# A change to a kernel

A Trainium2 kernel in raw Bass. Each change is traced through the code before it is run; then its result is given, and at the end why.

## The inputs

From the reference program:

~~~python
kernel_name = 'mk_adaln_ffn_d1_seqx_r8_1f7107'
~~~

The reference program's inputs, by name, type and shape:

~~~text
x: float32 [32, 32, 256]
itok_B_1_198: int32 [32]
L0_cond_weights: float32 [200, 32, 32]
L0_ffn_gate_w: float32 [256, 8]
L0_ffn_w1: float32 [8, 256, 1024]
L0_ffn_b1: float32 [8, 1024]
L0_ffn_w2: float32 [8, 1024, 256]
L0_ffn_b2: float32 [8, 256]
L0_ffn_wd: float32 [8, 256, 32]
L0_ffn_wu: float32 [8, 32, 256]
L0_ffn_sw1: float32 [256, 1024]
L0_ffn_sb1: float32 [1024]
L0_ffn_sw2: float32 [1024, 256]
L0_ffn_sb2: float32 [256]
L0_ffn_swd: float32 [256, 32]
L0_ffn_swu: float32 [32, 256]
~~~

## The kernel

This version passes the check below. Parts that the changes do not touch are left out, as marked.

~~~python
from contextlib import ExitStack
import concourse.bass as bass
from concourse import mybir
F32 = mybir.dt.float32
F32R = mybir.dt.float32r
BF16 = mybir.dt.bfloat16
I32 = mybir.dt.int32
U32 = mybir.dt.uint32
ALU = mybir.AluOpType
ACT = mybir.ActivationFunctionType
AX_X = mybir.AxisListType.X
P = 128
B, C, D = 32, 32, 256
T = B * C
NT = T // P
SPT = P // C
E, K = 8, 2
H = 4 * D
RANK = 32
CAP = int(T * 1.25 / E)
SLOTS = K * CAP
SHARED_SCALE = 0.2
KD = D // P
NF = H // P
HT = NF + 1
HALF = T // 2
HTILES = HALF // P
QUARTER = HALF // 2
QTILES = QUARTER // P
EARLY = HTILES + QTILES
LAST = E + 2
ROW = D + 4
VALUES = 5
ST = (SLOTS + P - 1) // P
ST_ROWS = [min(P, SLOTS - s * P) for s in range(ST)]
LEAST = K * T // E
TILES = [ST] * (E - 1) + [LEAST // P]
SCATTERS = sum(TILES)
CHUNKS = 4
WIDE = 2
FC = H // CHUNKS
FT = NF // CHUNKS
FEW = 2 * P + P // 4
STEP = P // 8
COUNT_AT = 4
MAP_AT = 2
TOKENS_AFTER = (3, 4, 5, 6)
ROWS_FROM = E // 2
STEPS_AT = (2, 4)
SIZES = [FEW - STEP * sum(r >= s for s in STEPS_AT) for r in range(E)]
WARM_UP = 4
WARM_ON = 20
TURN_D = C // 2
ON_ACT, ON_POOL = (3, 2), (1, 0)
OUT_OF_REACH = -1.0e30
PAST_END = float(1 << 20)
N_BIAS1, N_SBIAS1 = E * NF, NF
N_BIAS = N_BIAS1 + N_SBIAS1
LOW = 3 * RANK
LOW_GATE = LOW + 2 * E
def build(nc, x, itok, cond_w, gate_w, w1, b1, w2, b2, wd, wu, sw1, sb1, sw2, sb2, swd, swu, out, slot_rows, cond_rows):
    with ExitStack() as ctx:
        def sb(name, shape, dt=F32):
            return ctx.enter_context(nc.sbuf_tensor(name, shape, dt))
        def bank(name):
            return ctx.enter_context(nc.psum_tensor(name, [P, 512], F32))
        def sem(name):
            return ctx.enter_context(nc.semaphore(name))
# ... lines 69 to 73 left out
        before = sb("before", [P, P], BF16)
# ... lines 75 to 125 left out
        empty_row = sb("empty_row", [P, D])
        warm_act = sb("warm_act", [P, 1])
        x_in = sb("x_in", [P, NT, D])
        cond_g = sb("cond_g", [B, C * C])
        cond_diag = sb("cond_diag", [P, NT, P])
        token_row = sb("token_row", [P, NT, D])
        base = sb("base", [P, NT, D])
# ... lines 133 to 135 left out
        xs_h = sb("xs_h", [P, KD, SLOTS], F32R)
        xs_l = sb("xs_l", [P, KD, SLOTS], F32R)
# ... lines 138 to 144 left out
        wd_raw = sb("wd_raw", [P, KD, RANK])
        w2_raw = sb("w2_raw", [P, NF, D])
        wu_raw = sb("wu_raw", [P, D])
        w1_h = [sb(f"w1_h{i}", [P, KD, H], F32R) for i in range(2)]
        w1_l = [sb(f"w1_l{i}", [P, KD, H], F32R) for i in range(2)]
        wd_h = [sb(f"wd_h{i}", [P, KD, 3, RANK], F32R) for i in range(2)]
        wd_l = [sb(f"wd_l{i}", [P, KD, 3, RANK], F32R) for i in range(2)]
        w2_h = [sb(f"w2_h{i}", [P, NF, D], F32R) for i in range(2)]
        w2_l = [sb(f"w2_l{i}", [P, NF, D], F32R) for i in range(2)]
        wu_s = [sb(f"wu_s{i}", [P, D], F32R) for i in range(2)]
        gelu_f = sb("gelu_f", [P, 3, HALF])
# ... lines 156 to 158 left out
        hid_h = sb("hid_h", [P, NF, HALF], F32R)
        hid_l = sb("hid_l", [P, NF, HALF], F32R)
        low_s = sb("low_s", [P, HALF], F32R)
        low_last = xct_h[:, 0, 0:QUARTER]
        itok_in = sem("itok_in")
        x_loaded = [sem(f"x_loaded{h}") for h in range(2)]
        gate_in = sem("gate_in")
# ... lines 166 to 194 left out
        low_ready = sem("low_ready")
# ... lines 196 to 218 left out
        wd_hi = sem("wd_hi")
        wd_lo = sem("wd_lo")
        w2_hi = sem("w2_hi")
        w2_lo = sem("w2_lo")
        wu_hi = sem("wu_hi")
        wu_lo = sem("wu_lo")
        hid_made = sem("hid_made")
        hid_gelu = sem("hid_gelu")
        hid_split = sem("hid_split")
        low_last_gelu = sem("low_last_gelu")
# ... lines 229 to 235 left out
        slots_turned = sem("slots_turned")
        slots_hi = sem("slots_hi")
        slots_lo = sem("slots_lo")
# ... lines 239 to 242 left out
        out_v = out[0:T, :].rearrange("(t p) f -> p t f", p=P)
        spare_v = out[T:T + SLOTS, :].rearrange("(p j) f -> p j f", p=64)
        cond_v = cond_w.rearrange("s c d -> s (c d)")
        cond_dc = cond_g[:, :].rearrange("b (c d) -> b d c", c=C)
        diag_v = cond_t.rearrange("c (d t g) -> c g t d", d=C, g=SPT)
        sw1_v = sw1.rearrange("(k p) f -> p k f", p=P)
        swd_v = swd.rearrange("(k p) r -> p k r", p=P)
# ... lines 250 to 253 left out
        w2_v = w2.rearrange("e (t p) f -> e p t f", p=P)
        wd_v = wd.rearrange("e (k p) r -> e p k r", p=P)
        def hid_count(u, j):
            return u * HT + (j + 1) - (1 if u == LAST else 0)
        def diag_part(h, g):
            t = slice(h * HTILES, (h + 1) * HTILES)
            return cond_diag[g * C:(g + 1) * C, t, g * C:g * C + TURN_D], diag_v[:, g, t, 0:TURN_D]
        def spread_part(h, g):
            t = slice(h * HTILES, (h + 1) * HTILES)
            spread = y_ps[1][0:C, :].rearrange("c (d t g) -> c g t d", t=NT, g=SPT)
            return cond_diag[g * C:(g + 1) * C, t, g * C + TURN_D:(g + 1) * C], spread[:, g, t, :]
        def hid_before(v):
            return v * HT
        def wd_pair(v, par):
            if v > 0:
                return wd_h[par][:, :, :, :], wd_l[par][:, :, :, :]
            return [w[:, :, 0:LOW].rearrange("p k (g r) -> p k g r", g=3) for w in (low_gate_h, low_gate_l)]
        def made_count(u, j):
            if u == 1 and j == 0:
                return 2
            return hid_count(u, j) + (1 if u == 0 and j > 0 else 0)
        def hid_banks(u):
            if u == 0:
                six = [hid_ps[2], y_ps[1], y_ps[0], hid_ps[0], hid_ps[1], turn_ps[1]]
                return six + six[:HT - len(six)]
            if u == 1:
                return [row_ps] + [hid_ps[j % 3] for j in range(1, HT)]
            return turn_ps + hid_ps + turn_ps[:1] + hid_ps
        def hid_bank(u, j):
            return hid_banks(u)[j]
        def held_by(u, j):
            tiles = [i for i in range(1 if u == LAST else 0, j) if hid_banks(u)[i] is hid_banks(u)[j]]
            return tiles[-1] if tiles else None
        token_bank = [hid_bank(0, j) for j in TOKENS_AFTER]
        rows_bank = [y_ps[0], y_ps[1], row_ps]
        def rows_tiles(e):
            return [ST - 1] * (TILES[e] == ST) + list(range(ST - 1))
        TURNED_AT = 2
        def y_before(v):
            return EARLY + sum(KD if e < ROWS_FROM else TILES[e] for e in range(v - 2))
# ... lines 294 to 312 left out
            def load_second(v):
                sp.wait_ge(w2_lo, v * CHUNKS)
                sp.dma_start(w2_raw[:, :, :], w2_v[at_rank[v]] if v <= E else sw2_v).then_inc(w2_in, 16)
# ... lines 316 to 356 left out
        def _(pool):
# ... lines 358 to 361 left out
            pool.memset(ones[:, :], 1.0).then_inc(consts, 1)
            pool.wait_ge(itok_in, 16)
            pool.indirect_dma_start(
                out=cond_g[:, :], out_offset=None, in_=cond_v,
                in_offset=bass.IndirectOffsetOnAxis(ap=itok_col[:, 0:1].bitcast(U32), axis=0)).then_inc(cond_in, 16)
            pool.memset(empty_row[:, :], 0.0).then_inc(empty_made, 1)
            pool.iota(rank_of[:, :, :], pattern=[[0, NT], [-1, E]], base=E, channel_multiplier=0,
                      allow_small_or_imprecise_dtypes=True).then_inc(consts, 1)
            pool.wait_ge(consts, 2)
            pool.affine_select(out=before[:, :], in_=ones[:, :], compare_op=ALU.is_gt, fill=0.0, base=0,
# ... lines 372 to 384 left out
            pool.iota(row_of[:, :, :], pattern=[[1, E], [0, E]], base=0, channel_multiplier=0,
                      allow_small_or_imprecise_dtypes=True).then_inc(consts, 1)
            pool.iota(col_of[:, :, :], pattern=[[0, E], [1, E]], base=0, channel_multiplier=0,
                      allow_small_or_imprecise_dtypes=True).then_inc(consts, 1)
            def wd_hi_part(v, par):
                if v >= 2:
                    pool.wait_ge(hid_made, hid_before(v))
                pool.wait_ge(wd_in, 16 * (v + 1))
                pool.tensor_copy(wd_pair(v, par)[0], wd_raw[:, :, :].unsqueeze(2).to_broadcast(
                    [P, KD, 3, RANK])).then_inc(wd_hi, 1)
            def wu_hi_part(v, par):
                if v >= 2:
                    pool.wait_ge(y_made, y_before(v))
                pool.wait_ge(wu_in, 64 * (v + 1))
                pool.tensor_copy(wu_s[par][:, :], wu_raw[:, :]).then_inc(wu_hi, 1)
            def gather(e, par):
                if e >= 2:
                    pool.wait_ge(slots_turned, (e - 1) * KD)
                for s in range(TILES[e]):
                    n = ST_ROWS[s]
                    pool.indirect_dma_start(
                        out=slot_in[par][0:n, s, :], out_offset=None, in_=x_rows,
                        in_offset=bass.IndirectOffsetOnAxis(ap=slot_src[0:n, e, s:s + 1].bitcast(U32),
                                                            axis=0)).then_inc(slots_in[par], 16)
# ... lines 409 to 434 left out
            def rank(ins):
                ranks[0] += 1
                ins.then_inc(ranking, 1)
                pool.wait_ge(ranking, ranks[0])
# ... lines 439 to 470 left out
            def period(e, par):
                if e + 2 < E:
                    gather(e + 2, par)
                if e + 2 <= E:
                    wd_hi_part(e + 2, par)
                wu_hi_part(e + 2, par)
                if e == 1:
                    pool.wait_ge(base_out, 48)
                    pool.wait_ge(spare_out, 16)
                if e > 0:
                    combine(e - 1, 1 - par)
# ... lines 482 to 485 left out
        def _(act):
# ... lines 487 to 489 left out
            def w1_chunk(v, par, c, n=1):
                if c == 0:
                    act.wait_ge(w1_in, 16 * (v + 1))
                cols = slice(c * FC, (c + n) * FC)
                act.activation(w1_h[par][:, :, cols], w1_raw[:, :, cols], ACT.Copy).then_inc(w1_hi, n)
            def w2_chunk(v, par, c, n=1):
                if c == 0:
                    act.wait_ge(w2_in, 16 * (v + 1))
                    if v >= 2:
                        act.wait_ge(y_made, y_before(v))
                rows = slice(c * FT, (c + n) * FT)
                act.activation(w2_h[par][:, rows, :], w2_raw[:, rows, :], ACT.Copy).then_inc(w2_hi, n)
# ... lines 502 to 512 left out
            def xct_hi_half(h):
                for k in range(KD):
                    act.wait_ge(xct_made, h * KD + k + 1)
                    src = hid_ps[k] if h == 0 else turn_ps[k]
                    act.activation(xct_h[:, k, h * HALF:(h + 1) * HALF], src[:, :], ACT.Copy).then_inc(xct_hi, 1)
            def copy_rows(b):
                act.wait_ge(rows_made, b + 1)
                act.activation(token_row[:, 2 * b:2 * b + 2, :],
                               token_bank[b][:, :].rearrange("p (t f) -> p t f", t=2), ACT.Copy).then_inc(rows_copied, 1)
            def keep_xct(h):
                for k in range(KD):
                    act.wait_ge(xct_lo, h * KD + k + 1)
                    src = hid_ps[k] if h == 0 else turn_ps[k]
                    act.activation(xct_f[:, k, h * HALF:(h + 1) * HALF], src[:, :], ACT.Copy).then_inc(xct_kept, 1)
# ... lines 527 to 531 left out
            def gelu_tile(u, j, n, bias):
                act.wait_ge(hid_made, made_count(u, j))
                if u == 1 and j == 0:
                    act.wait_ge(y_made, HTILES)
                if u == 0 and j < 3:
                    pass
                else:
                    act.wait_ge(hid_split, hid_count(u, j) - 3)
                src = hid_bank(u, j)
                if j == 0:
                    act.activation(gelu_f[2 * RANK:3 * RANK, 0, 0:n], src[2 * RANK:3 * RANK, 0:n], ACT.Gelu)
                    act.activation(low_s[0:LOW, 0:n], src[0:LOW, 0:n], ACT.Gelu).then_inc(hid_gelu, 1)
                else:
                    act.activation(gelu_f[:, j % 3, 0:n], src[:, 0:n], ACT.Gelu, bias=bias(j - 1))
                    act.activation(hid_h[:, j - 1, 0:n], src[:, 0:n], ACT.Gelu, bias=bias(j - 1)).then_inc(hid_gelu, 1)
            def slots_hi_part():
                for k in range(KD):
                    act.activation(xs_h[:, k, :], turn_ps[k][:, 0:SLOTS], ACT.Copy).then_inc(slots_hi, 1)
            shared_bias = lambda f: bias_t[:, N_BIAS1 + f:N_BIAS1 + f + 1]
            for j in range(HT):
# ... lines 552 to 574 left out
            for c in range(CHUNKS):
                w2_chunk(1, 1, c)
                if c == 0:
                    act.wait_ge(slots_turned, KD)
                    slots_hi_part()
            def period(e, par):
                act.wait_ge(bias_sorted, min(e, 1) + 1)
                for j in range(HT):
                    gelu_tile(e + 2, j, SLOTS, lambda f: bias_s[:, e, f:f + 1])
                for c in range(0, CHUNKS, WIDE):
                    w1_chunk(e + 2, par, c, WIDE)
                    if c == 0 and e < E - 1:
                        act.wait_ge(slots_turned, e * KD + 2 * KD)
                        slots_hi_part()
                for c in range(0, CHUNKS, WIDE):
                    w2_chunk(e + 2, par, c, WIDE)
                for m in range(KD if e < ROWS_FROM else 0):
                    act.wait_ge(y_made, y_before(e + 2) + (m + 1))
                    act.activation(y_t[:, m, :], y_ps[m][:, 0:SLOTS], ACT.Copy).then_inc(y_copied, 1)
            for e in range(E):
                period(e, e % 2)
# ... lines 596 to 600 left out
        def _(dve):
# ... lines 602 to 604 left out
            dve.memset(less_high[:, :], 0.0)
            dve.memset(low_s[LOW:P, :].bitcast(F32), 0.0).then_inc(low_ready, 1)
            dve.wait_ge(low_ready, 1)
            dve.memset(less_high[RANK:2 * RANK, :], -1.0)
            dve.memset(less_high[LOW:LOW + 1, :], -1.0)
            dve.memset(low_s[LOW:LOW + 2, :].bitcast(F32), 1.0).then_inc(low_ready, 1)
            def w1_chunk(c, par, v, n=1):
                dve.wait_ge(w1_hi, v * CHUNKS + c + n)
                cols = slice(c * FC, (c + n) * FC)
                dve.tensor_tensor(w1_l[par][:, :, cols], w1_raw[:, :, cols], w1_h[par][:, :, cols].bitcast(F32),
                                  ALU.subtract).then_inc(w1_lo, n)
            def w2_chunk(c, par, v, n=1):
                dve.wait_ge(w2_hi, v * CHUNKS + c + n)
                rows = slice(c * FT, (c + n) * FT)
                dve.tensor_tensor(w2_l[par][:, rows, :], w2_raw[:, rows, :], w2_h[par][:, rows, :].bitcast(F32),
                                  ALU.subtract).then_inc(w2_lo, n)
            def wd_part(par, v):
                dve.wait_ge(wd_hi, v + 1)
                hi, lo = wd_pair(v, par)
                dve.tensor_tensor(lo, wd_raw[:, :, :].unsqueeze(2).to_broadcast([P, KD, 3, RANK]), hi.bitcast(F32),
                                  ALU.subtract).then_inc(wd_lo, 1)
            def wu_part(par, v):
                dve.wait_ge(wu_hi, v + 1)
                dve.wait_ge(low_ready, 2)
                dve.scalar_tensor_tensor(out=wu_s[par][:, :], in0=wu_s[par][:, :].bitcast(F32), scalar=less_high[:, 0:1],
                                         in1=wu_raw[:, :], op0=ALU.mult, op1=ALU.add).then_inc(wu_lo, 1)
            def split_tile(u, j, n):
                dve.wait_ge(hid_gelu, hid_count(u, j))
                if j == 0:
                    lo = slice(2 * RANK, 3 * RANK)
                    dve.tensor_tensor(low_s[lo, 0:n], gelu_f[lo, 0, 0:n], low_s[lo, 0:n].bitcast(F32),
                                      ALU.subtract).then_inc(hid_split, 1)
                else:
                    dve.tensor_tensor(hid_l[:, j - 1, 0:n], gelu_f[:, j % 3, 0:n], hid_h[:, j - 1, 0:n].bitcast(F32),
                                      ALU.subtract).then_inc(hid_split, 1)
            dve.wait_ge(cond_in, 16)
            dve.transpose(cond_t[:, 0:TURN_D * B], cond_dc[:, 0:TURN_D, :]).then_inc(cond_turned, 1)
            dve.wait_ge(cond_spread, 1)
            for h in range(2):
# ... lines 644 to 651 left out
            def xct_lo_half(h):
                for k in range(KD):
                    dve.wait_ge(xct_hi, h * KD + k + 1)
                    src = hid_ps[k] if h == 0 else turn_ps[k]
                    cols = slice(h * HALF, (h + 1) * HALF)
                    dve.tensor_tensor(xct_l[:, k, cols], src[:, :], xct_h[:, k, cols].bitcast(F32),
                                      ALU.subtract).then_inc(xct_lo, 1)
            def copy_scores(h):
                dve.wait_ge(hid_made, made_count(h, 0))
                dve.tensor_copy(scores[:, h * HALF:(h + 1) * HALF], hid_bank(h, 0)[LOW:LOW_GATE, :]).then_inc(scores_copied, 1)
# ... lines 662 to 669 left out
            def step(ins):
                steps[0] += 1
                ins.then_inc(route, 1)
                dve.wait_ge(route, steps[0])
            def over_e(ap):
                return ap.unsqueeze(2).to_broadcast([P, NT, E])
# ... lines 676 to 690 left out
            def centre():
                dve.tensor_tensor(expd[:, :, 0:E], logits[:, :, :], over_e(top[0][:, :]), ALU.subtract)
                dve.tensor_tensor(expd[:, :, E], top[1][:, :], top[0][:, :], ALU.subtract).then_inc(centred, 1)
            def make_values():
                dve.wait_ge(expd_made, 1)
                step(dve.tensor_reduce(denom[:, :], expd[:, :, 0:E], AX_X, ALU.add))
                step(dve.reciprocal(weight[:, :, 0], denom[:, :]))
                step(dve.tensor_tensor(weight[:, :, 1], expd[:, :, E], weight[:, :, 0], ALU.mult))
                step(dve.tensor_copy(values[:, :, :, 2], weight[:, :, :]))
                step(dve.tensor_tensor(weight_rest[:, :, :], weight[:, :, :], values[:, :, :, 2], ALU.subtract))
                step(dve.tensor_copy(values[:, :, :, 3], weight_rest[:, :, :]))
                step(dve.tensor_tensor(values[:, :, :, 4], weight_rest[:, :, :], values[:, :, :, 3], ALU.subtract))
# ... lines 703 to 721 left out
            def compare_places(k):
                dve.tensor_tensor(at_place[:, :, k, :], place_of[:, :, k:k + 1].to_broadcast([P, NT, P]),
                                  place_number[:, :].unsqueeze(1).to_broadcast([P, NT, P]),
                                  ALU.is_equal).then_inc(at_place_made, 1)
# ... lines 726 to 750 left out
            def sort_biases(ranks):
                n = ranks.stop - ranks.start
                dve.tensor_tensor(picks[:, ranks, :, :], bias_t[:, 0:N_BIAS1].rearrange("p (e f) -> p f e", e=E).unsqueeze(
                    1).to_broadcast([P, n, NF, E]), has_rank[:, ranks, :].unsqueeze(2).to_broadcast([P, n, NF, E]),
                    ALU.mult).then_inc(bias_picked, 1)
                dve.wait_ge(bias_picked, 1 + (ranks.start > 0))
                dve.tensor_reduce(bias_s[:, ranks, :], picks[:, ranks, :, :], AX_X, ALU.add).then_inc(bias_sorted, 1)
# ... lines 758 to 775 left out
            def shared_row(t):
                dve.wait_ge(y_made, t + 1)
                dve.scalar_tensor_tensor(out=base[:, t, :], in0=y_ps[t % 2][:, 0:D], scalar=SHARED_SCALE,
                                         in1=x_in[:, t, :], op0=ALU.mult, op1=ALU.add).then_inc(base_done, 1)
            def slots_lo_part(e):
                for k in range(KD):
                    dve.wait_ge(slots_hi, e * KD + (k + 1))
                    dve.tensor_tensor(xs_l[:, k, :], turn_ps[k][:, 0:SLOTS], xs_h[:, k, :].bitcast(F32),
                                      ALU.subtract).then_inc(slots_lo, 1)
# ... lines 785 to 794 left out
            def weigh_made(e):
                dve.wait_ge(combined, e * (16 * ST))
                dve.wait_ge(slots_sided, 1)
                for i, s in enumerate(rows_tiles(e)):
                    n = ST_ROWS[s]
                    dve.wait_ge(y_made, y_before(e + 2) + (i + 1))
                    dve.tensor_scalar(y_row[0:n, s, :], rows_bank[s][0:n, 0:D], slot_w[0:n, e, s:s + 1], None,
                                      ALU.mult).then_inc(y_weighted, 1)
# ... lines 803 to 845 left out
            def low_of_last():
                dve.wait_ge(low_last_gelu, 1)
                lo = slice(2 * RANK, LOW)
                dve.tensor_tensor(low_last[lo, :], base[lo, NT - 1, :], low_last[lo, :].bitcast(F32),
                                  ALU.subtract).then_inc(low_last_made, 1)
                dve.memset(low_last[LOW:P, :].bitcast(F32), 0.0).then_inc(low_ready, 1)
                dve.wait_ge(low_ready, 3)
                dve.memset(low_last[LOW:LOW + 2, :].bitcast(F32), 1.0).then_inc(low_last_made, 1)
            def period(e, par, rows=True):
                for j in range(HT):
                    split_tile(e + 2, j, SLOTS)
                    if e == 0 and 1 <= j < CHUNKS - 1:
                        w2_chunk(j + 1, 1, 1)
                    if e == 1 and j == HT - 1:
                        low_of_last()
                    if rows and j == 3:
                        if e - 1 < ROWS_FROM:
                            weigh_rows(e - 1, 1 - par)
                        else:
                            weigh_made(e - 1)
                    if rows and j == 2:
                        w2_chunk(CHUNKS - WIDE, 1 - par, e + 1, WIDE)
                for c in range(0, CHUNKS, WIDE):
                    w1_chunk(c, par, e + 2, WIDE)
                    if c == 0:
                        if e + 2 <= E:
                            wd_part(par, e + 2)
                        wu_part(par, e + 2)
                        if e < E - 1:
                            slots_lo_part(e + 1)
                if e == 0:
                    sort_biases(slice(1, E))
                w2_chunk(0, par, e + 2, WIDE)
            period(0, 0, rows=False)
            for e in range(1, E):
                period(e, e % 2)
            def last_row(t):
                dve.wait_ge(y_made, y_before(LAST) + (t - EARLY + 1))
                dve.wait_ge(sums_back, 16)
                for cols in [slice(0, D)] if t < NT - 1 else [slice(k * P, (k + 1) * P) for k in range(KD)]:
                    dve.scalar_tensor_tensor(out=base[:, t, cols], in0=y_ps[t % 2][:, cols], scalar=SHARED_SCALE,
                                             in1=base[:, t, cols], op0=ALU.mult, op1=ALU.add).then_inc(base_done, 1)
# ... lines 888 to 895 left out
        def _(pe):
            def three(out_ap, l_h, l_l, r_h, r_l, start, stop):
                pe.matmul(out_ap, l_h, r_h, start=start, stop=False)
                pe.matmul(out_ap, l_h, r_l, start=False, stop=False)
                return pe.matmul(out_ap, l_l, r_h, start=False, stop=stop)
# ... lines 901 to 924 left out
            def make_rows(b):
                pe.wait_ge(xct_kept, 2 * KD)
                pe.wait_ge(hid_gelu, hid_count(0, TOKENS_AFTER[b]))
                for t in (2 * b, 2 * b + 1):
                    for k in range(KD):
                        ins = pe.transpose(token_bank[b][:, (t % 2) * D + k * P:(t % 2) * D + (k + 1) * P],
                                           xct_f[:, k, t * P:(t + 1) * P], ident[:, :])
                ins.then_inc(rows_made, 1)
            def gate_tokens():
                pe.wait_ge(scores_copied, 2)
                pe.wait_ge(xct_kept, 1)
                for t in range(NT):
                    ins = pe.transpose(turn_ps[0][:, t * 2 * E:(t + 1) * 2 * E], scores[:, t * P:(t + 1) * P],
                                       ident[0:2 * E, 0:2 * E])
                ins.then_inc(logits_made, 1)
# ... lines 940 to 950 left out
            def hidden(u, j, par, v, x_h, x_l, cols, n):
                if j > 0 and (j - 1) % FT == 0:
                    pe.wait_ge(w1_lo, v * CHUNKS + ((j - 1) // FT + 1))
                if j == 0:
                    pe.wait_ge(wd_lo, v + 1)
                if u < 2 and j == 0:
                    pe.wait_ge(gate_lo, 1)
                    pe.wait_ge(xct_lo, (u + 1) * KD)
                elif held_by(u, j) is not None:
                    pe.wait_ge(hid_gelu, hid_count(u, held_by(u, j)))
                elif u == 1:
                    pe.wait_ge(hid_gelu, hid_count(0, HT - 1))
                m = P if j > 0 else LOW if u > 1 else LOW_GATE
                dst = hid_bank(u, j)[0:m, 0:n]
                for k in range(KD):
                    if j == 0 and u < 2:
                        l_h, l_l = low_gate_h[:, k, :], low_gate_l[:, k, :]
                    elif j == 0:
                        l_h, l_l = (w[:, k, :, :].rearrange("p g r -> p (g r)") for w in (wd_h[par], wd_l[par]))
                    else:
                        l_h, l_l = (w[:, k, (j - 1) * P:j * P] for w in (w1_h[par], w1_l[par]))
                    ins = three(dst, l_h, l_l, x_h[:, k, cols], x_l[:, k, cols], k == 0, k == KD - 1)
                ins.then_inc(hid_made, 1)
            def shared_out(h, t, midway=lambda: None):
                n = h * HTILES + t
                if t == 0:
                    pe.wait_ge(wu_lo, 1)
                    pe.wait_ge(hid_split, h * HT + 1)
                if n >= 2:
                    pe.wait_ge(base_done, n - 1)
                elif n == 0:
                    pe.wait_ge(hid_gelu, hid_count(0, HT - 1))
                dst = y_ps[n % 2][:, 0:D]
                cols = slice(t * P, (t + 1) * P)
                pe.matmul(dst, low_s[:, cols], wu_s[0][:, :], start=True, stop=False)
                for f in range(NF):
                    if n == 0 and f % FT == 0:
                        pe.wait_ge(w2_lo, f // FT + 1)
                    if f == NF // 2:
                        midway()
                    if t == 0:
                        pe.wait_ge(hid_split, h * HT + (f + 2))
                    ins = three(dst, hid_h[:, f, cols], hid_l[:, f, cols], w2_h[0][:, f, :], w2_l[0][:, f, :],
                                False, f == NF - 1)
                ins.then_inc(y_made, 1)
            def expert_out(e, m, par, size):
                v = e + 1
                if m == 0:
                    pe.wait_ge(w2_lo, v * CHUNKS + CHUNKS)
                    pe.wait_ge(wu_lo, v + 1)
                    if e == 0:
                        pe.wait_ge(base_done, EARLY)
                    else:
                        pe.wait_ge(y_weighted, e * ST)
                dst = y_ps[m][:, 0:size]
                cols = slice(m * P, (m + 1) * P)
                pe.wait_ge(hid_split, hid_count(e + 2, 0))
                pe.matmul(dst, wu_s[par][:, cols], low_s[:, 0:size], start=True, stop=False)
                for f in range(NF):
                    if m == 0:
                        pe.wait_ge(hid_split, hid_count(e + 2, f + 1))
                    ins = three(dst, w2_h[par][:, f, cols], w2_l[par][:, f, cols], hid_h[:, f, 0:size],
                                hid_l[:, f, 0:size], False, f == NF - 1)
                ins.then_inc(y_made, 1)
            def rows_out(e, par, size):
                v = e + 1
                pe.wait_ge(w2_lo, v * CHUNKS + CHUNKS)
                pe.wait_ge(wu_lo, v + 1)
                pe.wait_ge(y_weighted, e * ST)
                pe.wait_ge(hid_split, hid_count(e + 2, 0))
                tiles = [s for s in rows_tiles(e) if size > s * P]
                for s in tiles:
                    n = min(P, size - s * P)
                    dst = rows_bank[s][0:n, 0:D]
                    cols = slice(s * P, s * P + n)
                    pe.matmul(dst, low_s[:, cols], wu_s[par][:, :], start=True, stop=False)
                    for f in range(NF):
                        if s == tiles[0]:
                            pe.wait_ge(hid_split, hid_count(e + 2, f + 1))
                        ins = three(dst, hid_h[:, f, cols], hid_l[:, f, cols], w2_h[par][:, f, :], w2_l[par][:, f, :],
                                    False, f == NF - 1)
                    ins.then_inc(y_made, 1 + (TILES[e] - len(tiles) if s == tiles[0] else 0))
            def turn_slots(e, par, tiles):
                pe.wait_ge(slots_in[par], 16 * sum(TILES[par:e + 1:2]))
                if e == 0:
                    pe.wait_ge(consts, 12)
                    pe.wait_ge(slots_sided, 1)
                else:
                    pe.wait_ge(slots_lo, e * KD)
                for k in range(KD):
                    if e > 0:
                        pe.wait_ge(hid_gelu, hid_count(e + 1, max(j for j in range(HT) if hid_bank(e + 1, j) is turn_ps[k])))
                    for s in range(tiles):
                        ins = pe.transpose(turn_ps[k][:, s * P:(s + 1) * P], slot_in[par][:, s, k * P:(k + 1) * P],
                                           ident[:, :])
                    ins.then_inc(slots_turned, 1)
            def turn_results(e):
                pe.wait_ge(y_copied, e * KD + 1)
                if e > 0:
                    pe.wait_ge(y_weighted, e * ST)
                for m in range(KD):
                    if m > 0:
                        pe.wait_ge(y_copied, e * KD + (m + 1))
                    for s in range(ST):
                        n = ST_ROWS[s]
                        dst = (y_ps[0][0:n, m * P:(m + 1) * P] if s == 0
                               else row_ps[0:n, (s - 1) * D + m * P:(s - 1) * D + (m + 1) * P])
                        ins = pe.transpose(dst, y_t[:, m, s * P:s * P + n], ident[:, :])
                        if m == KD - 1:
                            ins.then_inc(y_turned, 1)
# ... lines 1061 to 1096 left out
            def last_quarter():
                for j in range(1, HT):
                    hidden(LAST, j, 1, E + 1, xct_h, xct_l, slice(HALF + QUARTER, T), QUARTER)
                pe.wait_ge(w2_lo, (E + 2) * CHUNKS)
                pe.wait_ge(wu_lo, E + 2)
                pe.wait_ge(y_weighted, SCATTERS)
                pe.wait_ge(low_last_made, 2)
                for t in range(QTILES):
                    dst = y_ps[(EARLY + t) % 2][:, 0:D]
                    cols = slice(t * P, (t + 1) * P)
                    pe.matmul(dst, low_last[:, cols], wu_s[1][:, :], start=True, stop=False)
                    for f in range(NF):
                        if t == 0:
                            pe.wait_ge(hid_split, hid_count(LAST, f + 1))
                        ins = three(dst, hid_h[:, f, cols], hid_l[:, f, cols], w2_h[1][:, f, :], w2_l[1][:, f, :],
                                    False, f == NF - 1)
                    ins.then_inc(y_made, 1)
            def experts(sizes):
                for e, size in enumerate(sizes):
                    other = (e + 1) % 2
                    pe.wait_ge(slots_lo, (e + 1) * KD)
                    for j in range(HT):
                        hidden(e + 2, j, other, e + 1, xs_h, xs_l, slice(0, size), size)
                        if 0 < e <= ROWS_FROM and j == TURNED_AT:
                            turn_results(e - 1)
                    if e < E - 1:
                        turn_slots(e + 1, other, (sizes[e + 1] + P - 1) // P)
                    if e < ROWS_FROM:
                        for m in range(KD):
                            expert_out(e, m, other, size)
                    else:
                        rows_out(e, other, size)
                last_quarter()
            pe.wait_ge(used_known, 1)
            most = pe.value_load(most_used[0:1, 0:1], min_val=0, max_val=SLOTS)
# ... lines 1132 to 1135 left out
_INS = ["x", "itok_B_1_198", "L0_cond_weights", "L0_ffn_gate_w", "L0_ffn_w1", "L0_ffn_b1", "L0_ffn_w2", "L0_ffn_b2",
        "L0_ffn_wd", "L0_ffn_wu", "L0_ffn_sw1", "L0_ffn_sb1", "L0_ffn_sw2", "L0_ffn_sb2", "L0_ffn_swd", "L0_ffn_swu"]
def kernel(**inputs):
# ... lines 1139 to 1143 left out
    for name in _INS:
        a = np.ascontiguousarray(inputs[name])
        arrays[f"in_{name}"] = a
        args.append(nc.dram_tensor(f"in_{name}", a.shape, mybir.dt.from_np(a.dtype), kind="ExternalInput").ap())
    out = nc.dram_tensor("out_rows", (T + SLOTS, D), F32, kind="ExternalOutput").ap()
    slot_rows = nc.dram_tensor("slot_rows", (E * SLOTS, ROW), F32, kind="Internal").ap()
    cond_rows = nc.dram_tensor("cond_rows", (B, C * C), F32, kind="Internal").ap()
# ... lines 1151 to 1154 left out
~~~

## The check

Each version is built for the chip and then run in the instruction-level simulator with its race detector on. The run must end, and the outputs must be finite and agree with the reference within bounds. A version can fail by a data race, a semaphore race, a deadlock, NaN or inf, wrong values, a read of memory that it has not written, or a refusal by the build. The simulator fills memory that was never written with NaN and refuses most reads of bytes that still belong to an earlier tile.

## Change 1, to the kernel above

~~~diff
--- before.py
+++ after.py
@@ -44,6 +44,7 @@
 STEP = P // 8
 COUNT_AT = 4
 MAP_AT = 2
+LOW_MIDWAY = 2
 TOKENS_AFTER = (3, 4, 5, 6)
 ROWS_FROM = E // 2
 STEPS_AT = (2, 4)
@@ -126,7 +127,7 @@
         empty_row = sb("empty_row", [P, D])
         warm_act = sb("warm_act", [P, 1])
         x_in = sb("x_in", [P, NT, D])
-        cond_g = sb("cond_g", [B, C * C])
+        cond_g = sb("cond_g", [P, C * C])
         cond_diag = sb("cond_diag", [P, NT, P])
         token_row = sb("token_row", [P, NT, D])
         base = sb("base", [P, NT, D])
@@ -147,8 +148,7 @@
         wu_raw = sb("wu_raw", [P, D])
         w1_h = [sb(f"w1_h{i}", [P, KD, H], F32R) for i in range(2)]
         w1_l = [sb(f"w1_l{i}", [P, KD, H], F32R) for i in range(2)]
-        wd_h = [sb(f"wd_h{i}", [P, KD, 3, RANK], F32R) for i in range(2)]
-        wd_l = [sb(f"wd_l{i}", [P, KD, 3, RANK], F32R) for i in range(2)]
+        wd_s = [sb(f"wd_s{i}", [P, KD, 4, RANK], F32R) for i in range(2)]
         w2_h = [sb(f"w2_h{i}", [P, NF, D], F32R) for i in range(2)]
         w2_l = [sb(f"w2_l{i}", [P, NF, D], F32R) for i in range(2)]
         wu_s = [sb(f"wu_s{i}", [P, D], F32R) for i in range(2)]
@@ -159,6 +159,9 @@
         hid_h = sb("hid_h", [P, NF, HALF], F32R)
         hid_l = sb("hid_l", [P, NF, HALF], F32R)
         low_s = sb("low_s", [P, HALF], F32R)
+        low_b = sb("low_b", [P, SLOTS], F32R)
+        low_f = cond_g[0:2 * RANK, 0:SLOTS]
+        low_of = [low_b, low_s]
         low_last = xct_h[:, 0, 0:QUARTER]
         itok_in = sem("itok_in")
         x_loaded = [sem(f"x_loaded{h}") for h in range(2)]
@@ -222,6 +225,11 @@
         w2_lo = sem("w2_lo")
         wu_hi = sem("wu_hi")
         wu_lo = sem("wu_lo")
+        low_made = sem("low_made")
+        low_copied = sem("low_copied")
+        low_summed = sem("low_summed")
+        low_gelu = sem("low_gelu")
+        low_split = sem("low_split")
         hid_made = sem("hid_made")
         hid_gelu = sem("hid_gelu")
         hid_split = sem("hid_split")
@@ -243,7 +251,7 @@
         out_v = out[0:T, :].rearrange("(t p) f -> p t f", p=P)
         spare_v = out[T:T + SLOTS, :].rearrange("(p j) f -> p j f", p=64)
         cond_v = cond_w.rearrange("s c d -> s (c d)")
-        cond_dc = cond_g[:, :].rearrange("b (c d) -> b d c", c=C)
+        cond_dc = cond_g[0:B, :].rearrange("b (c d) -> b d c", c=C)
         diag_v = cond_t.rearrange("c (d t g) -> c g t d", d=C, g=SPT)
         sw1_v = sw1.rearrange("(k p) f -> p k f", p=P)
         swd_v = swd.rearrange("(k p) r -> p k r", p=P)
@@ -254,7 +262,7 @@
         w2_v = w2.rearrange("e (t p) f -> e p t f", p=P)
         wd_v = wd.rearrange("e (k p) r -> e p k r", p=P)
         def hid_count(u, j):
-            return u * HT + (j + 1) - (1 if u == LAST else 0)
+            return u * HT + (j + 1) if u < 2 else 2 * HT + (u - 2) * NF + j
         def diag_part(h, g):
             t = slice(h * HTILES, (h + 1) * HTILES)
             return cond_diag[g * C:(g + 1) * C, t, g * C:g * C + TURN_D], diag_v[:, g, t, 0:TURN_D]
@@ -262,12 +270,14 @@
             t = slice(h * HTILES, (h + 1) * HTILES)
             spread = y_ps[1][0:C, :].rearrange("c (d t g) -> c g t d", t=NT, g=SPT)
             return cond_diag[g * C:(g + 1) * C, t, g * C + TURN_D:(g + 1) * C], spread[:, g, t, :]
-        def hid_before(v):
-            return v * HT
         def wd_pair(v, par):
             if v > 0:
-                return wd_h[par][:, :, :, :], wd_l[par][:, :, :, :]
+                return wd_s[par][:, :, 0:2, :], wd_s[par][:, :, 2:4, :]
             return [w[:, :, 0:LOW].rearrange("p k (g r) -> p k g r", g=3) for w in (low_gate_h, low_gate_l)]
+        def wd_copies(v):
+            return wd_raw[:, :, :].unsqueeze(2).to_broadcast([P, KD, 2 if v > 0 else 3, RANK])
+        def gelu_at(u, j):
+            return gelu_f[:, (hid_count(u, j) - 1) % 3, :]
         def made_count(u, j):
             if u == 1 and j == 0:
                 return 2
@@ -282,7 +292,7 @@
         def hid_bank(u, j):
             return hid_banks(u)[j]
         def held_by(u, j):
-            tiles = [i for i in range(1 if u == LAST else 0, j) if hid_banks(u)[i] is hid_banks(u)[j]]
+            tiles = [i for i in range(1 if u > 1 else 0, j) if hid_banks(u)[i] is hid_banks(u)[j]]
             return tiles[-1] if tiles else None
         token_bank = [hid_bank(0, j) for j in TOKENS_AFTER]
         rows_bank = [y_ps[0], y_ps[1], row_ps]
@@ -362,7 +372,7 @@
             pool.memset(ones[:, :], 1.0).then_inc(consts, 1)
             pool.wait_ge(itok_in, 16)
             pool.indirect_dma_start(
-                out=cond_g[:, :], out_offset=None, in_=cond_v,
+                out=cond_g[0:B, :], out_offset=None, in_=cond_v,
                 in_offset=bass.IndirectOffsetOnAxis(ap=itok_col[:, 0:1].bitcast(U32), axis=0)).then_inc(cond_in, 16)
             pool.memset(empty_row[:, :], 0.0).then_inc(empty_made, 1)
             pool.iota(rank_of[:, :, :], pattern=[[0, NT], [-1, E]], base=E, channel_multiplier=0,
@@ -387,11 +397,10 @@
             pool.iota(col_of[:, :, :], pattern=[[0, E], [1, E]], base=0, channel_multiplier=0,
                       allow_small_or_imprecise_dtypes=True).then_inc(consts, 1)
             def wd_hi_part(v, par):
-                if v >= 2:
-                    pool.wait_ge(hid_made, hid_before(v))
+                if v > 2:
+                    pool.wait_ge(low_made, v - 2)
                 pool.wait_ge(wd_in, 16 * (v + 1))
-                pool.tensor_copy(wd_pair(v, par)[0], wd_raw[:, :, :].unsqueeze(2).to_broadcast(
-                    [P, KD, 3, RANK])).then_inc(wd_hi, 1)
+                pool.tensor_copy(wd_pair(v, par)[0], wd_copies(v)).then_inc(wd_hi, 1)
             def wu_hi_part(v, par):
                 if v >= 2:
                     pool.wait_ge(y_made, y_before(v))
@@ -542,8 +551,17 @@
                     act.activation(gelu_f[2 * RANK:3 * RANK, 0, 0:n], src[2 * RANK:3 * RANK, 0:n], ACT.Gelu)
                     act.activation(low_s[0:LOW, 0:n], src[0:LOW, 0:n], ACT.Gelu).then_inc(hid_gelu, 1)
                 else:
-                    act.activation(gelu_f[:, j % 3, 0:n], src[:, 0:n], ACT.Gelu, bias=bias(j - 1))
+                    act.activation(gelu_at(u, j)[:, 0:n], src[:, 0:n], ACT.Gelu, bias=bias(j - 1))
                     act.activation(hid_h[:, j - 1, 0:n], src[:, 0:n], ACT.Gelu, bias=bias(j - 1)).then_inc(hid_gelu, 1)
+            def low_copy(e):
+                act.wait_ge(low_made, e + 1)
+                if e > 0:
+                    act.wait_ge(low_split, e)
+                act.activation(low_f[:, :], hid_bank(e + 2, 0)[2 * RANK:4 * RANK, 0:SLOTS], ACT.Copy).then_inc(low_copied, 1)
+            def low_gelu_part(e):
+                act.wait_ge(low_summed, e + 1)
+                act.activation(low_of[e % 2][0:2 * RANK, 0:SLOTS], low_f[:, :], ACT.Gelu)
+                act.activation(low_f[0:RANK, :], low_f[0:RANK, :], ACT.Gelu).then_inc(low_gelu, 1)
             def slots_hi_part():
                 for k in range(KD):
                     act.activation(xs_h[:, k, :], turn_ps[k][:, 0:SLOTS], ACT.Copy).then_inc(slots_hi, 1)
@@ -579,15 +597,23 @@
                     slots_hi_part()
             def period(e, par):
                 act.wait_ge(bias_sorted, min(e, 1) + 1)
-                for j in range(HT):
+                if e == 0:
+                    low_copy(0)
+                for j in range(1, HT):
+                    if e == 0 and j == 2:
+                        low_gelu_part(0)
                     gelu_tile(e + 2, j, SLOTS, lambda f: bias_s[:, e, f:f + 1])
+                if e < E - 1:
+                    act.wait_ge(slots_turned, e * KD + 2 * KD)
+                    slots_hi_part()
                 for c in range(0, CHUNKS, WIDE):
                     w1_chunk(e + 2, par, c, WIDE)
-                    if c == 0 and e < E - 1:
-                        act.wait_ge(slots_turned, e * KD + 2 * KD)
-                        slots_hi_part()
-                for c in range(0, CHUNKS, WIDE):
-                    w2_chunk(e + 2, par, c, WIDE)
+                if e < E - 1:
+                    low_copy(e + 1)
+                w2_chunk(e + 2, par, 0, WIDE)
+                if e < E - 1:
+                    low_gelu_part(e + 1)
+                w2_chunk(e + 2, par, WIDE, WIDE)
                 for m in range(KD if e < ROWS_FROM else 0):
                     act.wait_ge(y_made, y_before(e + 2) + (m + 1))
                     act.activation(y_t[:, m, :], y_ps[m][:, 0:SLOTS], ACT.Copy).then_inc(y_copied, 1)
@@ -607,7 +633,10 @@
             dve.wait_ge(low_ready, 1)
             dve.memset(less_high[RANK:2 * RANK, :], -1.0)
             dve.memset(less_high[LOW:LOW + 1, :], -1.0)
+            dve.memset(low_b[LOW:P, :].bitcast(F32), 0.0).then_inc(low_ready, 1)
+            dve.wait_ge(low_ready, 2)
             dve.memset(low_s[LOW:LOW + 2, :].bitcast(F32), 1.0).then_inc(low_ready, 1)
+            dve.memset(low_b[LOW:LOW + 2, :].bitcast(F32), 1.0).then_inc(low_ready, 1)
             def w1_chunk(c, par, v, n=1):
                 dve.wait_ge(w1_hi, v * CHUNKS + c + n)
                 cols = slice(c * FC, (c + n) * FC)
@@ -621,11 +650,10 @@
             def wd_part(par, v):
                 dve.wait_ge(wd_hi, v + 1)
                 hi, lo = wd_pair(v, par)
-                dve.tensor_tensor(lo, wd_raw[:, :, :].unsqueeze(2).to_broadcast([P, KD, 3, RANK]), hi.bitcast(F32),
-                                  ALU.subtract).then_inc(wd_lo, 1)
+                dve.tensor_tensor(lo, wd_copies(v), hi.bitcast(F32), ALU.subtract).then_inc(wd_lo, 1)
             def wu_part(par, v):
                 dve.wait_ge(wu_hi, v + 1)
-                dve.wait_ge(low_ready, 2)
+                dve.wait_ge(low_ready, 4)
                 dve.scalar_tensor_tensor(out=wu_s[par][:, :], in0=wu_s[par][:, :].bitcast(F32), scalar=less_high[:, 0:1],
                                          in1=wu_raw[:, :], op0=ALU.mult, op1=ALU.add).then_inc(wu_lo, 1)
             def split_tile(u, j, n):
@@ -635,8 +663,17 @@
                     dve.tensor_tensor(low_s[lo, 0:n], gelu_f[lo, 0, 0:n], low_s[lo, 0:n].bitcast(F32),
                                       ALU.subtract).then_inc(hid_split, 1)
                 else:
-                    dve.tensor_tensor(hid_l[:, j - 1, 0:n], gelu_f[:, j % 3, 0:n], hid_h[:, j - 1, 0:n].bitcast(F32),
+                    dve.tensor_tensor(hid_l[:, j - 1, 0:n], gelu_at(u, j)[:, 0:n], hid_h[:, j - 1, 0:n].bitcast(F32),
                                       ALU.subtract).then_inc(hid_split, 1)
+            def low_sum(e):
+                dve.wait_ge(low_copied, e + 1)
+                dve.tensor_tensor(low_f[:, :], hid_bank(e + 2, 0)[0:2 * RANK, 0:SLOTS], low_f[:, :],
+                                  ALU.add).then_inc(low_summed, 1)
+            def low_lo(e):
+                dve.wait_ge(low_gelu, e + 1)
+                low = low_of[e % 2]
+                dve.tensor_tensor(low[2 * RANK:LOW, 0:SLOTS], low_f[0:RANK, :], low[0:RANK, 0:SLOTS].bitcast(F32),
+                                  ALU.subtract).then_inc(low_split, 1)
             dve.wait_ge(cond_in, 16)
             dve.transpose(cond_t[:, 0:TURN_D * B], cond_dc[:, 0:TURN_D, :]).then_inc(cond_turned, 1)
             dve.wait_ge(cond_spread, 1)
@@ -849,11 +886,15 @@
                 dve.tensor_tensor(low_last[lo, :], base[lo, NT - 1, :], low_last[lo, :].bitcast(F32),
                                   ALU.subtract).then_inc(low_last_made, 1)
                 dve.memset(low_last[LOW:P, :].bitcast(F32), 0.0).then_inc(low_ready, 1)
-                dve.wait_ge(low_ready, 3)
+                dve.wait_ge(low_ready, 5)
                 dve.memset(low_last[LOW:LOW + 2, :].bitcast(F32), 1.0).then_inc(low_last_made, 1)
             def period(e, par, rows=True):
-                for j in range(HT):
+                if e == 0:
+                    low_sum(0)
+                for j in range(1, HT):
                     split_tile(e + 2, j, SLOTS)
+                    if e == 0 and j == 1:
+                        low_lo(0)
                     if e == 0 and 1 <= j < CHUNKS - 1:
                         w2_chunk(j + 1, 1, 1)
                     if e == 1 and j == HT - 1:
@@ -865,17 +906,21 @@
                             weigh_made(e - 1)
                     if rows and j == 2:
                         w2_chunk(CHUNKS - WIDE, 1 - par, e + 1, WIDE)
+                if e < E - 1:
+                    slots_lo_part(e + 1)
                 for c in range(0, CHUNKS, WIDE):
                     w1_chunk(c, par, e + 2, WIDE)
                     if c == 0:
                         if e + 2 <= E:
                             wd_part(par, e + 2)
                         wu_part(par, e + 2)
-                        if e < E - 1:
-                            slots_lo_part(e + 1)
+                if e < E - 1:
+                    low_sum(e + 1)
                 if e == 0:
                     sort_biases(slice(1, E))
                 w2_chunk(0, par, e + 2, WIDE)
+                if e < E - 1:
+                    low_lo(e + 1)
             period(0, 0, rows=False)
             for e in range(1, E):
                 period(e, e % 2)
@@ -952,25 +997,34 @@
                 if j > 0 and (j - 1) % FT == 0:
                     pe.wait_ge(w1_lo, v * CHUNKS + ((j - 1) // FT + 1))
                 if j == 0:
-                    pe.wait_ge(wd_lo, v + 1)
-                if u < 2 and j == 0:
+                    pe.wait_ge(wd_lo, 1)
                     pe.wait_ge(gate_lo, 1)
                     pe.wait_ge(xct_lo, (u + 1) * KD)
                 elif held_by(u, j) is not None:
                     pe.wait_ge(hid_gelu, hid_count(u, held_by(u, j)))
                 elif u == 1:
                     pe.wait_ge(hid_gelu, hid_count(0, HT - 1))
-                m = P if j > 0 else LOW if u > 1 else LOW_GATE
+                elif 1 < u < LAST and hid_bank(u, j) is hid_bank(u, 0):
+                    pe.wait_ge(low_summed, u - 1)
+                m = P if j > 0 else LOW_GATE
                 dst = hid_bank(u, j)[0:m, 0:n]
                 for k in range(KD):
-                    if j == 0 and u < 2:
+                    if j == 0:
                         l_h, l_l = low_gate_h[:, k, :], low_gate_l[:, k, :]
-                    elif j == 0:
-                        l_h, l_l = (w[:, k, :, :].rearrange("p g r -> p (g r)") for w in (wd_h[par], wd_l[par]))
                     else:
                         l_h, l_l = (w[:, k, (j - 1) * P:j * P] for w in (w1_h[par], w1_l[par]))
                     ins = three(dst, l_h, l_l, x_h[:, k, cols], x_l[:, k, cols], k == 0, k == KD - 1)
                 ins.then_inc(hid_made, 1)
+            def low_tile(e, size):
+                par = (e + 1) % 2
+                pe.wait_ge(slots_lo, (e + 1) * KD)
+                pe.wait_ge(wd_lo, e + 2)
+                dst = hid_bank(e + 2, 0)[:, 0:size]
+                for k in range(KD):
+                    both = wd_s[par][:, k, :, :].rearrange("p g r -> p (g r)")
+                    pe.matmul(dst, both, xs_h[:, k, 0:size], start=(k == 0), stop=False)
+                    ins = pe.matmul(dst, both, xs_l[:, k, 0:size], start=False, stop=(k == KD - 1))
+                ins.then_inc(low_made, 1)
             def shared_out(h, t, midway=lambda: None):
                 n = h * HTILES + t
                 if t == 0:
@@ -993,7 +1047,7 @@
                     ins = three(dst, hid_h[:, f, cols], hid_l[:, f, cols], w2_h[0][:, f, :], w2_l[0][:, f, :],
                                 False, f == NF - 1)
                 ins.then_inc(y_made, 1)
-            def expert_out(e, m, par, size):
+            def expert_out(e, m, par, size, midway=lambda: None):
                 v = e + 1
                 if m == 0:
                     pe.wait_ge(w2_lo, v * CHUNKS + CHUNKS)
@@ -1004,27 +1058,31 @@
                         pe.wait_ge(y_weighted, e * ST)
                 dst = y_ps[m][:, 0:size]
                 cols = slice(m * P, (m + 1) * P)
-                pe.wait_ge(hid_split, hid_count(e + 2, 0))
-                pe.matmul(dst, wu_s[par][:, cols], low_s[:, 0:size], start=True, stop=False)
+                pe.wait_ge(low_split, e + 1)
+                pe.matmul(dst, wu_s[par][:, cols], low_of[e % 2][:, 0:size], start=True, stop=False)
                 for f in range(NF):
+                    if f == LOW_MIDWAY:
+                        midway()
                     if m == 0:
                         pe.wait_ge(hid_split, hid_count(e + 2, f + 1))
                     ins = three(dst, w2_h[par][:, f, cols], w2_l[par][:, f, cols], hid_h[:, f, 0:size],
                                 hid_l[:, f, 0:size], False, f == NF - 1)
                 ins.then_inc(y_made, 1)
-            def rows_out(e, par, size):
+            def rows_out(e, par, size, midway):
                 v = e + 1
                 pe.wait_ge(w2_lo, v * CHUNKS + CHUNKS)
                 pe.wait_ge(wu_lo, v + 1)
                 pe.wait_ge(y_weighted, e * ST)
-                pe.wait_ge(hid_split, hid_count(e + 2, 0))
+                pe.wait_ge(low_split, e + 1)
                 tiles = [s for s in rows_tiles(e) if size > s * P]
                 for s in tiles:
                     n = min(P, size - s * P)
                     dst = rows_bank[s][0:n, 0:D]
                     cols = slice(s * P, s * P + n)
-                    pe.matmul(dst, low_s[:, cols], wu_s[par][:, :], start=True, stop=False)
+                    pe.matmul(dst, low_of[e % 2][:, cols], wu_s[par][:, :], start=True, stop=False)
                     for f in range(NF):
+                        if s == tiles[-1] and f == LOW_MIDWAY:
+                            midway()
                         if s == tiles[0]:
                             pe.wait_ge(hid_split, hid_count(e + 2, f + 1))
                         ins = three(dst, hid_h[:, f, cols], hid_l[:, f, cols], w2_h[par][:, f, :], w2_l[par][:, f, :],
@@ -1114,18 +1172,20 @@
             def experts(sizes):
                 for e, size in enumerate(sizes):
                     other = (e + 1) % 2
-                    pe.wait_ge(slots_lo, (e + 1) * KD)
-                    for j in range(HT):
+                    if e == 0:
+                        low_tile(0, size)
+                    for j in range(1, HT):
                         hidden(e + 2, j, other, e + 1, xs_h, xs_l, slice(0, size), size)
                         if 0 < e <= ROWS_FROM and j == TURNED_AT:
                             turn_results(e - 1)
                     if e < E - 1:
                         turn_slots(e + 1, other, (sizes[e + 1] + P - 1) // P)
+                    ahead = (lambda: low_tile(e + 1, sizes[e + 1])) if e < E - 1 else (lambda: None)
                     if e < ROWS_FROM:
-                        for m in range(KD):
-                            expert_out(e, m, other, size)
+                        expert_out(e, 0, other, size)
+                        expert_out(e, 1, other, size, ahead)
                     else:
-                        rows_out(e, other, size)
+                        rows_out(e, other, size, ahead)
                 last_quarter()
             pe.wait_ge(used_known, 1)
             most = pe.value_load(most_used[0:1, 0:1], min_val=0, max_val=SLOTS)
~~~

### Trace

1. The diff, in order.
 - `LOW_MIDWAY = 2` is new. `cond_g` grows to 128 partitions; its gather and `cond_dc` now use `[0:B]`.
 - `wd_h`/`wd_l` become `wd_s[i]` [P,2,4,32]. `low_b` [P,320], `low_f` (a view of `cond_g`) and `low_of` are new, with five semaphores.
 - `hid_count`, `wd_pair`, `wd_copies`, `gelu_at` and `held_by` change.
 - Pool: `wd_hi_part` waits on `low_made`.
 - ACT: `low_copy`, `low_gelu_part`; `slots_hi_part` moves ahead of the w1 chunks.
 - DVE: `low_b` memsets, `low_sum`, `low_lo`; `slots_lo_part` moves earlier.
 - PE: `low_tile` replaces `hidden(u>=2, 0)` and runs inside the previous expert's output.

2. Counts. HT = 9 and NF = 8. u=0,1 give 18 increments of `hid_gelu` and `hid_split`. Then `hid_count(2,1)` = 19, `hid_count(2,8)` = 26, `hid_count(3,1)` = 27, `hid_count(10,8)` = 90. The loops now run `range(1, HT)`, eight increments per expert, so they agree. `made_count` follows because `low_tile` increments `low_made`, not `hid_made`. In `gelu_f`, count 19 takes slot 0 and its previous holder is count 16; the wait `hid_count(u, j) - 3` is 16. For u<2 the slot is still j%3.

3. Arithmetic of `low_tile`. `both` holds [hi, hi, lo, lo], 128 columns. Rows 0-63 get hi·x twice and rows 64-127 lo·x twice, x being xs_h plus xs_l. `low_copy` moves rows 64:128 to `low_f[0:64]`; `low_sum` adds rows 0:64. The result is two copies of the sum. Gelu to `low[0:64]`, the fp32 Gelu to `low_f[0:32]`, and `low_lo` puts the remainder in rows 64:96. `wu_s` has high, remainder, high, matching h, h, l. Rows 96-97 are ones. The layout fits.

4. Operands. `low_sum` has one PSUM input; `low_lo`'s two SBUF inputs both start at partition 0, the same quadrant. The Trainium skill gives hang trouble only to inputs in different quadrants. PSUM is read by ACT and DVE only. Starts are 0, 64 and 96, legal.

5. Is `low_b` initialised? `low_ready`: `low_s` zero makes 1, wait 1, `low_b` zero makes 2, wait 2, ones make 3 and 4. `wu_part` waits 4, and PE waits `wu_lo` before using `low_b`. `low_last`'s memset brings 5, and its wait is 5. Rows 0:96 for all 320 columns come from Gelu and `low_lo`, under `low_split`. Closed.

6. Does bank turn_ps[0] clash? `hid_banks(u>=2)` puts turn_ps[0] at j=0 and j=5. `low_tile(e+1)` follows `turn_slots(e+1)`, which waited for tile 5's gelu, 18+8e+5. It then waits `slots_lo` (e+2)*2, and `slots_lo_part` waits `slots_hi`, so both readers of the turned slots have finished. Tile j=5 has `held_by` None and takes `pe.wait_ge(low_summed, u - 1)`, that is e+1, which comes after `low_copied` and so after ACT's read. Tile 1 in turn_ps[1] is covered by the `slots_lo` wait in `low_tile`, earlier on PE. Tiles 2-4 rest on the previous output's `hid_split` waits. LAST's tile 5 likewise.

7. Are `low_b`/`low_s` overwritten too early? `low_gelu_part(2)` writes `low_b`, last read by expert 0's output. It waits `low_summed` 3, behind `low_copied` 3, behind `low_made` 3 from `low_tile(2)` inside expert 1's output. PE matmuls complete in program order, as the Trainium skill states, so expert 0's reads are over. `low_gelu_part(1)` writes `low_s`, whose readers are shared outputs issued before the experts. Ordered.

8. `low_f` reuse. `low_copy(e)` for e>0 waits `low_split` e, so DVE's `low_lo(e-1)` read is done. In `low_gelu_part` the second activation overwrites `low_f[0:32]`, which the first reads: same engine, strict FIFO, and the later write follows the earlier read. DVE waits for `low_gelu` on the second, the shape of the `gelu_f`/`hid_h` pair. Could an early reader of `cond_g` remain? `dve.transpose` is long complete: `low_copy(0)` waits `low_made` 1, behind slot gathering and routing. Lines that may read the other half of `cond_g` are left out.

9. `wd_s` reuse. v=3 rewrites `wd_s[1]` last read by `low_tile(0)`; wait `low_made` 1 = v-2. v=8 waits 6, the completion of `low_tile(5)` with v=6. v=2 has no earlier occupant, since v=0 uses `low_gate`. DVE's lo half follows `wd_hi`. `low_tile(7)` waits `wd_lo` 9, and v=0..8 provide nine.

10. Deadlock at e=0. PE: `low_tile(0)`. ACT: `low_copy(0)`. DVE: `low_sum(0)`. ACT: gelu 1, `low_gelu_part(0)`. DVE: split 1, `low_lo(0)`. PE reaches j=5 with `low_summed` 1. After the splits, `turn_slots(1)`; ACT `slots_hi_part` waits `slots_turned` 4; DVE `slots_lo_part(1)`. ACT's w1 chunk 0 lets DVE pass `w1_chunk(0)` and `wd_part` (v=2, Pool's `wd_hi` 3 needing only `slots_turned` 2 and `wd_in`). PE finishes m=0, needing `low_split` 1, and two f steps of m=1, then `low_tile(1)` with `slots_lo` 4 and `wd_lo` 3. Then `low_copy(1)`, `low_sum(1)`, `w2_chunk`, `low_gelu_part(1)`, `low_lo(1)`. Each wait has an earlier producer.

11. Middle trip, e=4 (`rows_out`). Pool's `wd_hi_part(6)` needs `low_made` 4, reached in expert 2's output; `wu_hi_part(6)` needs expert 3's output. PE's `rows_out` waits `y_weighted` 12 from `weigh_rows(3)` at j=3 in the same DVE period, before the late `low_sum(5)`. `w2_lo` for v=5 completes at j=2. The midway call falls in the last listed tile at f=2, so `low_tile(5)` is issued once; sizes above 128 give at least two tiles. ACT's `w2_chunk(6, ...)` waits `y_made` for expert 3, already past. No cycle.

12. Last trip, e=7: no `slots`, `low_copy`, `low_sum` or `low_lo` for 8, and `ahead` is empty on PE. `last_quarter` uses `low_last`.

13. xs buffers. `slots_hi_part` moved ahead of `w1_chunk` still waits `slots_turned`, issued after all hidden tiles of e, so `xs_h` is free. w1 buffers remain protected by the preceding gelus.

14. Smaller `size`: ACT and DVE read 320 columns, of which the tail is stale but written earlier (the full 512 of turn_ps[0] carried xct), and PE consumes only `size`.

15. Space: `low_b` adds 1280 B, wd goes 3072 to 2048 B, and `cond_g` already reserved 4096 B on all partitions. Net growth is 256 B; the total cannot be formed.

16. Weighing: no fault found. The riskiest new access is `low_tile(e+1)` writing turn_ps[0] amid the previous output; the `slots_lo` wait closes its entry and `low_summed` its exit. The residue is unseen `cond_g` readers and space. The forecast is a pass.

Verdict before the run: it passes the check (chance of passing: 85 in 100).

### Result

The version failed with a data race.

~~~text
RaceCondition: Single-core race (core 0)
WRITE(cond_g) without proper synchronization with prior op READ(cond_g) which is Activation instruction #80, but this WRITE is only synchronized with Activation instructions through #77.
Prior Instruction I-803 : ACT Activation wait:S[low_summed]>=1 out=[dt.float32r@low_b_set:[[320, 64], [1, 320]]] in=[dt.float32@cond_g_set:[[1024, 64], [1, 320]], 0, 1, 0] func=ActivationFunctionType.Gelu 
Current Instruction I-804 : ACT Activation out=[dt.float32@cond_g_set:[[1024, 32], [1, 320]]] in=[dt.float32@cond_g_set:[[1024, 32], [1, 320]], 0, 1, 0] func=ActivationFunctionType.Gelu  update:S[low_gelu]++1
~~~

## Trying a fix

I-803 is the first activation of `low_gelu_part(0)`: it reads `low_f` (64 partitions, 320 columns of `cond_g`) and writes `low_b`. I-804 is the second, which writes the first 32 of those partitions in place. The READ is Activation instruction #80; the WRITE is synchronised only through #77, because I-804 carries no wait and `low_summed` was incremented before I-803 ran. Step 8 saw the pair but let issue order stand for completion. The line `act.activation(low_f[0:RANK, :], low_f[0:RANK, :], ...)` set it off. A repair can be a completion wait or an explicit drain between the two, or another destination. A destination needs no new count: `cond_g` has 1024 columns, and 320 to 639 suffice. `gelu_f` with `hid_h` likewise reads one source into two other places. `low_sum` is a single instruction in place.

~~~diff
--- before.py
+++ after.py
@@ -162,4 +162,5 @@
         low_b = sb("low_b", [P, SLOTS], F32R)
         low_f = cond_g[0:2 * RANK, 0:SLOTS]
+        low_full = cond_g[0:RANK, SLOTS:2 * SLOTS]
         low_of = [low_b, low_s]
         low_last = xct_h[:, 0, 0:QUARTER]
@@ -562,5 +563,5 @@
                 act.wait_ge(low_summed, e + 1)
                 act.activation(low_of[e % 2][0:2 * RANK, 0:SLOTS], low_f[:, :], ACT.Gelu)
-                act.activation(low_f[0:RANK, :], low_f[0:RANK, :], ACT.Gelu).then_inc(low_gelu, 1)
+                act.activation(low_full[:, :], low_f[0:RANK, :], ACT.Gelu).then_inc(low_gelu, 1)
             def slots_hi_part():
                 for k in range(KD):
@@ -673,5 +674,5 @@
                 dve.wait_ge(low_gelu, e + 1)
                 low = low_of[e % 2]
-                dve.tensor_tensor(low[2 * RANK:LOW, 0:SLOTS], low_f[0:RANK, :], low[0:RANK, 0:SLOTS].bitcast(F32),
+                dve.tensor_tensor(low[2 * RANK:LOW, 0:SLOTS], low_full[:, :], low[0:RANK, 0:SLOTS].bitcast(F32),
                                   ALU.subtract).then_inc(low_split, 1)
             dve.wait_ge(cond_in, 16)
~~~

Both activations now only read `low_f`. `low_lo` reads `low_full` after `low_gelu`, and the next `low_copy` waits `low_split`, so the next writes to both views follow every earlier reader. All counts and the space total stay; both SBUF inputs of `low_lo` still start at partition 0. The risks are a left-out late reader of the newly used `cond_g` columns, and a second race that the early stop hid in the later experts. A pass is expected. Chance of passing: 85 in 100.

The patched version passed the check.

The run confirms the separate destination: the race is gone and no second fault showed, though the patched version was not run on a chip. The patch cures the fault, since neither activation now writes what the other reads. It adds no wait and keeps the whole change; it takes 320 further columns of `cond_g` on 32 partitions. The printed code shows no other place to mend.

## Why change 1 failed

A write is checked against an earlier read on the same engine as well, and issue order on ACT does not count as synchronization; the rule comes from the message. Before the change the expert low tile was safe by its operands: both Gelus read PSUM and wrote `gelu_f` and `low_s`.

Chip harm is unclear and not run. The Trainium skill calls ScalarE's queue strict FIFO, but also gives back-to-back ACTIVATEs an overlap of about 93 ns.

The trace in hindsight. Step 8 went wrong. It met the exact pair and closed it: "same engine, strict FIFO, and the later write follows the earlier read". FIFO order of a queue was taken for completion order, with no statement cited that ACT finishes one instruction's reads before the next one's writes.

The same step said that DVE's wait on the second activation has "the shape of the `gelu_f`/`hid_h` pair". For the signal that is true, and the patched version keeps it. It gives no cover to the overwrite: those two activations read `src` in PSUM and write two other buffers.

The printed code also shows the kernel's care elsewhere: DVE waits `low_ready` between a memset and a second memset of the same rows, though both are on one engine. The recounted totals in steps 2, 6, 9 and 15 hold.

To carry over. When a change makes an instruction overwrite, even partly, what an earlier instruction on the same engine reads, look for an explicit drain between them or a wait between them, direct or through another engine, that follows the earlier one's completion. This checker does not accept ACT queue order in its place. A comparison with an existing pair holds only if the operands overlap the same way.
